# A change to a kernel

A Trainium2 kernel in raw Bass. Each change is traced through the code before it is run; then its result is given, and at the end why.

## The inputs

From the reference program:

~~~python
kernel_name = 'mk_xattn_ffn_d2_seqx_r8_d155b2'
~~~

The reference program's inputs, by name, type and shape:

~~~text
x: float32 [4, 512, 128]
ctx_768: float32 [4, 154, 96]
L0_xattn_Wq: float32 [128, 128]
L0_xattn_bq: float32 [128]
L0_xattn_Wk: float32 [96, 128]
L0_xattn_bk: float32 [128]
L0_xattn_Wv: float32 [96, 128]
L0_xattn_bv: float32 [128]
L0_xattn_Wo: float32 [128, 128]
L0_xattn_bo: float32 [128]
L0_ffn_wg: float32 [128, 8]
L0_ffn_W: float32 [8, 128, 128]
L0_ffn_b: float32 [8, 128]
L1_xattn_Wq: float32 [128, 512]
L1_xattn_Wk: float32 [96, 512]
L1_xattn_Wv: float32 [96, 512]
L1_xattn_Wo: float32 [512, 128]
L1_xattn_bo: float32 [128]
L1_ffn_gate_w: float32 [16, 128]
L1_ffn_bias_e: float32 [16]
L1_ffn_up_w: float32 [16, 64, 128]
L1_ffn_down_w: float32 [16, 128, 64]
L1_ffn_shared_up: float32 [256, 128]
L1_ffn_shared_down: float32 [128, 256]
~~~

## The kernel

This version passes the check below. Parts that the changes do not touch are left out, as marked.

~~~python
from contextlib import ExitStack
import concourse.bass as bass
from concourse import mybir
ALU = mybir.AluOpType
ACT = mybir.ActivationFunctionType
AX = mybir.AxisListType.X
F32 = mybir.dt.float32
BF16 = mybir.dt.bfloat16
U32 = mybir.dt.uint32
P = 128
B = 4
NQ = 512
QT = NQ // P
NK = 154
DC = 96
D = 128
H0, HD0 = 16, 8
GH = 4
CH = 5
ROWS = GH * NK
PAIRS0 = H0 // 2
SCALE0 = HD0 ** -0.5
TERMS = [(0, 0), (0, 1), (0, 2), (1, 0), (1, 1), (2, 0)]
KR = len(TERMS) * 2 * HD0
KM = KR + 2
ODD = 52
PW = 3 * P
# ... lines 28 to 31 left out
FIRST = [128 * j // NK for j in range(CH)]
WIDE = [min(128 * j + 127, ROWS - 1) // NK - FIRST[j] + 1 for j in range(CH)]
E0 = 8
CAP = B * NQ // E0
E1 = 16
NG = 4
HT = 10
RT = 8
UPS = [[0, 1, 2], [3, 4, 5], [6, 7], [8, 9]]
PAD = -1.0e30
HIT = 1.0e30
EPS = 1e-5
def build(nc, x, ctx, wk0, bk0, wv0, bv0, wq0, bq0, wo0, bo0, wg, we, be,
          wq1, wk1, wv1, wo1, bo1, gate_w, bias_e, up_w, down_w, sup_w, sdown_w,
          cf, cb, kones, out):
    qd = nc.dram_tensor("q_parts", [3, P, B, NQ], BF16, kind="Internal").ap()
    kd = nc.dram_tensor("k_parts", [3, P, B, NK], BF16, kind="Internal").ap()
    es = ExitStack()
    with es:
        def sb(name, shape, dt=F32):
            return es.enter_context(nc.sbuf_tensor(name, shape, dt))
# ... lines 53 to 59 left out
        before = cbs[:, P:2 * P]
# ... lines 61 to 94 left out
        qp = sb("qp", [P, 3, NQ], BF16)
        big = sb("big", [P, B * PAIRS0 * NQ // 2])
        qst = big[0:KM, :].bitcast(BF16).rearrange("p (b r n) -> p b r n", b=B, r=PAIRS0)
        keys = sb("keys", [P, B * PAIRS0 * PW // 2])
        kst = keys[0:KM, :].bitcast(BF16).rearrange("p (b r c) -> p b r c", b=B, r=PAIRS0)
        v0 = sb("v0", [P, B, CH, 4, GH, HD0 + 1])
        k1 = sb("k1", [P, B, PAIRS1, 2, NK])
        v1 = sb("v1", [P, B, CH, G1, 2, HD1 + 1])
        mx = sb("mx", [P, QT, H0])
        negm = sb("negm", [H0, NQ], BF16)
        rec0 = sb("rec0", [P, QT, GH])
        hh = keys[:, 0:HT * NQ].rearrange("p (t n) -> p t n", n=NQ)
        mxr = big[:, 0:4 * NQ].rearrange("p (t n) -> p t n", n=NQ)
        rr = big[:, 4 * NQ:9 * NQ].rearrange("p (t n) -> p t n", n=NQ)
        gg = big[:, 9 * NQ:13 * NQ].rearrange("p (t n) -> p t n", n=NQ)
        yT = big[:, 13 * NQ:14 * NQ]
        q1T = big[:, 13 * NQ:14 * NQ].rearrange("p (r n) -> p r n", n=P)
        mx1 = sb("mx1", [P, PAIRS1, 2])
        work = sb("work", [P, 4 * G1 * CH * P])
        s1 = work[:, 0:2 * G1 * CH * P].rearrange("p (t c) -> p t c", t=2)
        pt1 = work[:, 2 * G1 * CH * P:].rearrange("p (t c) -> p t c", t=2)
        rec1 = sb("rec1", [P, G1, GH])
        ao1 = big[:, 14 * NQ:15 * NQ]
        aoT1 = big[:, 15 * NQ:16 * NQ].rearrange("p (c n) -> p c n", n=P)
        qr = work[:, 9 * NQ:10 * NQ]
        nat = work[:, 0:8 * NQ].rearrange("p (t n) -> p t n", n=NQ)
        nat_we = nat[:, 0:2, :].rearrange("p t (e h) -> p (t e) h", h=P)
        nat_up = nat[:, 2:4, :].rearrange("p t (e h) -> p (t e) h", h=P)
        nat_dn = nat[:, 4:6, :].rearrange("p t (e h) -> p (t e) h", h=P)
        nat_sup = nat[:, 6, 0:256].rearrange("p (t h) -> p t h", h=P)
        nat_sdn = nat[:, 6, 256:512].rearrange("p (t h) -> p t h", h=P)
        nat_gw = nat[0:E1, 7, 0:P]
        lsh = sb("lsh", [P, QT, E1])
        lex = sb("lex", [P, QT, E1])
        tick = sb("tick", [P, 2])
        col = sb("col", [P, QT])
        col2 = sb("col2", [P, QT])
        gate = sb("gate", [P, B, QT])
        top = sb("top", [P, QT, 8])
        pin = sb("pin", [P, QT, 16])
        eout = sb("eout", [P, QT, 20])
        pout, gout = eout[:, :, 0:16], eout[:, :, 0:12]
        mk = sb("mk", [P, QT, E0], BF16)
        loc = sb("loc", [P, QT, E0])
        carry = sb("carry", [P, B + 1, E0])
        part = sb("part", [P, QT, P], BF16)
        km = part[:, :, 0:E0]
        c3 = part[:, :, 0:3 * E1].rearrange("p t (s e) -> p t s e", s=3)
        cT = sb("cT", [P, B, NQ], BF16)
        kTf = sb("kTf", [E0, NQ])
        sco = sb("sco", [P, QT, E1])
        scb = sb("scb", [P, QT, E1])
        two = sb("two", [P, QT * NG, 6])
        gin = sb("gin", [P, QT, 12])
        gm = sb("gm", [P, QT, NG])
        ein = sb("ein", [P, QT, 20])
        cw = sb("cw", [P, QT, E1])
        ps = [es.enter_context(nc.psum_tensor(f"ps{n}", [P, 512], F32)) for n in range(8)]
        s = {n: es.enter_context(nc.semaphore(n)) for n in (
            "ld_ctx ld_x ld_cf ld_cb ld_b ld_w0 ld_w1 ld_nat ld_kones zeros padded ones_row kst_free "
            "ctxT_ps ctxT_in pads k0_ps k0_f k0_hi k0_r k0_mid k0_r2 k0_lo k_wr k_st k_st2 c_pad k1_ps k1_lo k1_hi "
            "ctx4_in v_ps0 v_ps1 v0_in v1_in v_ones wt_ps wt_in "
            "q0_ps q0_f q0_hi q0_r q0_mid q0_r2 q0_lo q_wr q_st "
            "a_mp a_mx a_mT a_negm a_nm_st a_s a_exp a_pv a_rec a_nrm a_at a_ate a_op "
            "b_lg b_c b_sh b_ex b_mask b_pre b_loc b_keep b_kT b_kTb b_kTf b_bc b_mx b_mm b_bias b_yT b_y d_yT d_y "
            "c_q1 c_q1e c_qk c_mx c_sub c_tr c_exp c_pv c_rec c_nrm c_at c_ate c_op "
            "d_lg d_ex d_c d_c3 d_cTp d_cT d_up d_cb d_r d_g d_h d_dn out_wr "
            "xb0 xb2 r0 r1 r2 r3").split()}
        for k in range(4):
            for n in ("ln_st", "ln_ag", "ln_ve", "ln_rs", "ln_xn", "ln_xT", "ln_T"):
                s[f"{n}{k}"] = es.enter_context(nc.semaphore(f"{n}{k}"))
        s["ln_Tf1"] = es.enter_context(nc.semaphore("ln_Tf1"))
        s["ln_Tf3"] = es.enter_context(nc.semaphore("ln_Tf3"))
        def full(b, per, n, ring):
            return b * per + max(n + 1 - ring, 0)
        def phases(eng, first, step_a, step_b, step_c, step_d):
            first(0)
            with eng.Fori(1, B) as b:
                first(b)
            for step in (step_a, step_b, step_c, step_d):
                for i in range(QT):
                    step(0, None, i)
                for i in range(QT):
                    step(1, 0, i)
                with eng.Fori(2, B) as b:
                    for i in range(QT):
                        step(b, b - 1, i)
                for i in range(QT):
                    step(None, B - 1, i)
        RESID = {1: ("r0", 1), 2: ("r1", QT), 3: ("r2", QT)}
        block = es.enter_context(nc.Block())
        @block.sync
        def _(sp):
            sp.dma_start(ctxa, ctx.rearrange("b k c -> k b c")[0:P]).then_inc(s["ld_ctx"], 16)
            sp.dma_start(ctxb, ctx.rearrange("b k c -> k b c")[P:NK]).then_inc(s["ld_ctx"], 16)
            sp.dma_start(cfs[:], cf).then_inc(s["ld_cf"], 16)
            sp.dma_start(xs[:], x.rearrange("b (t p) d -> p (b t) d", p=P)).then_inc(s["ld_x"], 16)
            for dst, src in ((bo0s, bo0), (bo1s, bo1), (biases, bias_e)):
                sp.dma_start(dst[:], src.partition_broadcast(P)).then_inc(s["ld_b"], 16)
            sp.dma_start(wq1s[:], wq1).then_inc(s["ld_w1"], 16)
            sp.dma_start(wk1s, wk1).then_inc(s["ld_w1"], 16)
            sp.dma_start(wv1s, wv1).then_inc(s["ld_w1"], 16)
            sp.dma_start(wo1s[:], wo1.rearrange("(c p) n -> p c n", p=P)).then_inc(s["ld_w1"], 16)
            for n, have in enumerate(("k0_hi", "k0_mid", "k0_lo")):
                sp.wait_ge(s[have], 1)
                sp.dma_start(kd[n], kp[:, n, :].rearrange("p (b k) -> p b k", b=B)).then_inc(s["k_wr"], 16)
            sp.wait_ge(s["zeros"], 1)
            sp.wait_ge(s["k_wr"], 48)
            for t, (_, part) in enumerate(TERMS):
                for a in range(2):
                    for odd in range(2):
                        at = (t * 2 + a) * HD0
                        o = odd * ODD + a * NK
                        src = kd[part].rearrange("(r o a d) b k -> o a d b r k", o=2, a=2, d=HD0)[odd, a]
                        for b in range(B // 2):
                            sp.dma_start(kst[at:at + HD0, b, odd:PAIRS0:2, o:o + NK],
                                         src[:, b]).then_inc(s["k_st"], 16)
            sp.dma_start(kst[KR:KM].rearrange("p b (r o) c -> p (b r) (o c)", o=2),
                         kones.bitcast(BF16).unsqueeze(1).broadcast_to([2, B * PAIRS0 // 2, 2 * PW])).then_inc(s["ld_kones"], 16)
            def first(b):
                for n, have in enumerate(("q0_hi", "q0_mid", "q0_lo")):
                    sp.wait_ge(s[have], b + 1)
                    sp.dma_start(qd[n][:, b, :], qp[:, n, :]).then_inc(s["q_wr"], 16)
                sp.wait_ge(s["q_wr"], 48 * b + 48)
                for t, (part, _) in enumerate(TERMS):
                    sp.dma_start(qst[16 * t:16 * t + 16, b, :, :],
                                 qd[part].rearrange("(r q) b n -> q b r n", q=16)[:, b]).then_inc(s["q_st"], 16)
            def step_a(new, old, i):
                if new is not None and i == QT - 1:
                    sp.wait_ge(s["a_negm"], new + 1)
                    for a in range(2):
                        sp.dma_start(qst[KR + a:KR + a + 1, new, :, :],
                                     negm[a:H0:2, :]).then_inc(s["a_nm_st"], 16)
            def nothing(new, old, i):
                pass
            def step_d(new, old, i):
                if old is not None and i == QT - 1:
                    sp.wait_ge(s["r3"], old + 1)
                    sp.dma_start(out.rearrange("(b t p) d -> b p t d", b=B, p=P)[old],
                                 xs[:].rearrange("p (b t) d -> p b t d", b=B)[:, old]).then_inc(s["out_wr"], 16)
            phases(sp, first, step_a, nothing, nothing, step_d)
            sp.wait_ge(s["out_wr"], 16 * B)
        @block.gpsimd
        def _(pool):
            nc.gpsimd.memset(keys[0:KM, :].bitcast(U32), 0).then_inc(s["zeros"], 1)
            nc.gpsimd.memset(k1[:], 0.0).then_inc(s["padded"], 1)
            pool.wait_ge(s["ld_cf"], 16)
            def ln(k, b):
                pool.wait_ge(s[f"ln_ve{k}"], b + 1)
                nc.gpsimd.tensor_tensor(rstd[:, b, :], ve[:, b, :], minus_half, ALU.pow).then_inc(s[f"ln_rs{k}"], 1)
            def add_bias(k, b, bias, done):
                pool.wait_ge(s[f"ln_xn{k}"], QT * b + QT)
                xb = xs[:].rearrange("p (b t) d -> p b t d", b=B)[:, b]
                nc.gpsimd.tensor_tensor(xb, xb, bias[:].unsqueeze(1).broadcast_to([P, QT, D]), ALU.add)\
                    .then_inc(s[done], 1)
            pool.wait_ge(s["ld_b"], 48)
            def first(b):
                ln(0, b)
                pool.wait_ge(s["q0_hi"], b + 1)
                nc.gpsimd.tensor_tensor(qr, qf, qp[:, 0, :], ALU.subtract).then_inc(s["q0_r"], 1)
                pool.wait_ge(s["q0_mid"], b + 1)
                pool.wait_ge(s["q_wr"], 48 * b)
                nc.gpsimd.tensor_tensor(qp[:, 2, :], qr, qp[:, 1, :], ALU.subtract).then_inc(s["q0_lo"], 1)
                add_bias(0, b, bo0s, "xb0")
            def step_a(new, old, i):
                pass
            def step_b(new, old, i):
                if new is not None and i == 0:
                    ln(1, new)
            def step_c(new, old, i):
                if new is not None and i == 0:
                    ln(2, new)
                    add_bias(2, new, bo1s, "xb2")
            def step_d(new, old, i):
                if old is not None:
                    for j in ([0] if i == 0 else []) + ([i + 1] if i + 1 < QT else []):
                        for t in UPS[j]:
                            pool.wait_ge(s["d_r"], HT * old + t + 1)
                            pool.wait_ge(s["d_dn"], HT * old)
                            if t < RT:
                                pool.wait_ge(s["d_g"], RT * old + t + 1)
                            nc.gpsimd.tensor_tensor(hh[:, t, :], gg[:, t % 4, :] if t < RT else rr[:, t % 5, :],
                                                    rr[:, t % 5, :], ALU.mult).then_inc(s["d_h"], 1)
                if new is not None and i == 0:
                    ln(3, new)
            phases(pool, first, step_a, step_b, step_c, step_d)
        @block.scalar
        def _(act):
            for dst, src in ((wk0s[0:DC], wk0), (wk0s[DC:DC + 1], bk0.unsqueeze(0)), (wq0s[:], wq0),
                             (bq0s[:], bq0.unsqueeze(1)), (wv0s[0:DC], wv0), (wv0s[DC:DC + 1], bv0.unsqueeze(0)),
                             (wo0s[:], wo0)):
                act.dma_start(dst, src).then_inc(s["ld_w0"], 16)
            act.dma_start(cbs[:], cb.bitcast(BF16)).then_inc(s["ld_cb"], 16)
            for dst, src in ((wgs[:], wg), (bes[:], be), (nat_we, we.rearrange("e f h -> f e h")),
                             (nat_up, up_w.rearrange("(t u) i h -> (u i) t h", u=2)),
                             (nat_dn.rearrange("p t (u i) -> p t u i", u=2),
                              down_w.rearrange("(t u) d i -> d t u i", u=2)),
                             (nat_sup, sup_w.rearrange("(t p) h -> p t h", p=P)),
                             (nat_sdn, sdown_w.rearrange("d (t i) -> d t i", i=P)), (nat_gw, gate_w)):
                act.dma_start(dst, src).then_inc(s["ld_nat"], 16)
            for n in range(2):
                act.wait_ge(s["ctxT_ps"], n + 1)
                nc.scalar.activation(ctxT[0:DC, n * 2 * NK:(n + 1) * 2 * NK], ps[2 + n][0:DC, 0:2 * NK], ACT.Copy)\
                    .then_inc(s["ctxT_in"], 1)
            act.wait_ge(s["k0_f"], 2)
            nc.scalar.activation(kp[:, 0, :], kf, ACT.Copy).then_inc(s["k0_hi"], 1)
            act.wait_ge(s["k0_r"], 1)
            nc.scalar.activation(kp[:, 1, :], kr, ACT.Copy).then_inc(s["k0_mid"], 1)
            act.wait_ge(s["padded"], 1)
            for n in range(2 * PAIRS1):
                p, h = n // 2, n % 2
                act.wait_ge(s["k1_ps"], n + 1)
                nc.scalar.activation(k1[0:64, 2 * h:2 * h + 2, p, 0, :],
                                     ps[4 + n % 4][0:64, 0:2 * NK].rearrange("p (b k) -> p b k", b=2),
                                     ACT.Copy).then_inc(s["k1_lo"], 1)
            weights = [(weT[:, 0:4, :], 4), (weT[:, 4:8, :], 4), (upT[:, 0:4, :], 4), (upT[:, 4:8, :], 4),
                       (upT[:, 8:10, :], 2), (dnT[:, 0:4, :], 4), (dnT[:, 4:8, :], 4), (dnT[:, 8:10, :], 2)]
            for n, (dst, c) in enumerate(weights):
                act.wait_ge(s["wt_ps"], n + 1)
                nc.scalar.activation(dst, ps[2 + n % 2][:, 0:c * P].rearrange("p (t n) -> p t n", n=P), ACT.Copy)\
                    .then_inc(s["wt_in"], 1)
            act.wait_ge(s["wt_ps"], 9)
            nc.scalar.activation(gateT[:], ps[2][:, 0:E1], ACT.Copy).then_inc(s["wt_in"], 1)
            act.wait_ge(s["zeros"], 1)
            act.wait_ge(s["k_wr"], 48)
            for t, (_, part) in enumerate(TERMS):
                for a in range(2):
                    for odd in range(2):
                        at = (t * 2 + a) * HD0
                        o = odd * ODD + a * NK
                        src = kd[part].rearrange("(r o a d) b k -> o a d b r k", o=2, a=2, d=HD0)[odd, a]
                        for b in range(B // 2, B):
                            act.dma_start(kst[at:at + HD0, b, odd:PAIRS0:2, o:o + NK],
                                          src[:, b]).then_inc(s["k_st2"], 16)
            def lnT_out(k, b):
                act.wait_ge(s[f"ln_xT{k}"], b + 1)
                if k == 0:
                    act.wait_ge(s["q0_ps"], b)
                    nc.scalar.activation(lnTf[:], ps[0][:], ACT.Copy).then_inc(s["ln_T0"], 1)
                    return
                nc.scalar.activation(lnT[:, b, :], ps[0][:], ACT.Copy).then_inc(s[f"ln_T{k}"], 1)
                if k != 2:
                    act.wait_ge(s["b_lg" if k == 1 else "d_lg"], b)
                    nc.scalar.activation(lnTf[:], ps[0][:], ACT.Copy).then_inc(s[f"ln_Tf{k}"], 1)
            def first(b):
                lnT_out(0, b)
                act.wait_ge(s["q0_f"], b + 1)
                act.wait_ge(s["q_wr"], 48 * b)
                nc.scalar.activation(qp[:, 0, :], qf, ACT.Copy).then_inc(s["q0_hi"], 1)
                act.wait_ge(s["q0_r"], b + 1)
                nc.scalar.activation(qp[:, 1, :], qr, ACT.Copy).then_inc(s["q0_mid"], 1)
                act.wait_ge(s["v_ps1"], b + 1)
                for j in range(CH):
                    bank, at = ((6, 0), (6, 256), (7, 0), (7, 256), (6, 128))[j]
                    v = ps[bank][:, at:at + G1 * WIDE[j] * HD1].rearrange("p (g w d) -> p g w d", g=G1, w=WIDE[j])
                    for w in range(WIDE[j]):
                        nc.scalar.activation(v1[:, b, j, :, w, 0:HD1], v[:, :, w, :], ACT.Copy,
                                             scale=winmask[:, j, w:w + 1]).then_inc(s["v1_in"], 1)
            def step_a(new, old, i):
                if old is not None:
                    for n in range(CH * i, CH * i + CH):
                        act.wait_ge(s["a_s"], CH * 4 * old + n + 1)
                        act.wait_ge(s["a_pv"], full(old, CH * 4, n, 4))
                        nc.scalar.activation(pt0[:, n % 4, :], ps[4 + n % 2][:], ACT.Exp, scale=SCALE0)\
                            .then_inc(s["a_exp"], 1)
                    if i == QT - 1:
                        act.wait_ge(s["a_at"], old + 1)
                        nc.scalar.activation(aoT0[:], ps[1][:], ACT.Copy).then_inc(s["a_ate"], 1)
                if new is not None and i == QT - 1:
                    act.wait_ge(s["a_mT"], new + 1)
                    act.wait_ge(s["a_nm_st"], 32 * new)
                    nc.scalar.activation(negm[:], ps[0][0:H0, :], ACT.Copy, scale=-1.0).then_inc(s["a_negm"], 1)
            def step_b(new, old, i):
                if old is not None and i == QT - 1:
                    act.wait_ge(s["b_mm"], E0 * old + E0)
                    act.wait_ge(s["b_y"], old)
                    nc.scalar.activation(yT, ps[6][:], ACT.Copy).then_inc(s["b_yT"], 1)
                if new is None:
                    return
                if i == 0:
                    lnT_out(1, new)
                if i == 1:
                    act.wait_ge(s["b_sh"], new + 1)
                    nc.scalar.activation(lex[:, :, 0:E0], lsh[:, :, 0:E0], ACT.Exp).then_inc(s["b_ex"], 1)
                if i == 3:
                    act.wait_ge(s["b_kT"], new + 1)
                    kt = ps[0][0:E0, 0:256].bitcast(BF16)
                    nc.scalar.activation(cT[:, new, :], ps[0][:, 0:256].bitcast(BF16), ACT.Copy).then_inc(s["b_kTb"], 1)
                    act.wait_ge(s["b_bias"], new)
                    nc.scalar.activation(kTf[:], kt, ACT.Copy).then_inc(s["b_kTf"], 1)
            def step_c(new, old, i):
                def q1_out(b, i):
                    act.wait_ge(s["c_q1"], QT * b + i + 1)
                    act.wait_ge(s["c_qk"], 16 * b + 4 * i)
                    nc.scalar.activation(q1T.rearrange("p r n -> p (r n)"), ps[0][:], ACT.Copy).then_inc(s["c_q1e"], 1)
                def exps(b, i):
                    for u in range(3):
                        n = 3 * i + u
                        c = 512 if u < 2 else 256
                        act.wait_ge(s["c_tr"], 12 * b + n + 1)
                        act.wait_ge(s["c_pv"], full(b, 2 * QT, 2 * i + 1, 4))
                        nc.scalar.activation(pt1[:, i % 2, 512 * u:512 * u + c], ps[4 + n % 2][:, 0:c], ACT.Exp,
                                             scale=SCALE1).then_inc(s["c_exp"], 1)
                if old is not None:
# ... lines 399 to 406 left out
                    if i < QT - 2:
                        q1_out(old, i + 2)
                if new is not None and i == 0:
                    lnT_out(2, new)
            def step_d(new, old, i):
                if old is not None:
                    for j in ([0] if i == 0 else []) + ([i + 1] if i + 1 < QT else []):
                        for t in UPS[j]:
                            act.wait_ge(s["d_up"], HT * old + t + 1)
                            act.wait_ge(s["d_h"], full(old, HT, t, 5))
                            nc.scalar.activation(rr[:, t % 5, :], ps[2 + t % 2][:], ACT.Relu).then_inc(s["d_r"], 1)
                if old is not None and i == QT - 1:
                    act.wait_ge(s["d_dn"], HT * old + HT)
                    act.wait_ge(s["d_y"], old)
# ... lines 421 to 434 left out
        def _(pe):
# ... lines 436 to 438 left out
            for b in range(B):
# ... lines 440 to 442 left out
                if b % 2:
                    last.then_inc(s["ctxT_ps"], 1)
            pe.wait_ge(s["ctxT_in"], 2)
            pe.wait_ge(s["ones_row"], 1)
            pe.wait_ge(s["ld_w0"], 112)
            for n in range(2):
                mm(ps[4 + n][:, 0:2 * NK], wk0s, ctxT[:, n * 2 * NK:(n + 1) * 2 * NK], start=True, stop=True)\
                    .then_inc(s["k0_ps"], 1)
            pe.wait_ge(s["ld_w1"], 64)
            pe.wait_ge(s["k0_f"], 2)
            for n in range(2 * PAIRS1):
                p, h = n // 2, n % 2
                if n >= 4:
                    pe.wait_ge(s["k1_lo"], n - 3)
                    pe.wait_ge(s["k1_hi"], n - 3)
                mm(ps[4 + n % 4][:, 0:2 * NK], wk1s[:, p * P:(p + 1) * P],
                   ctxT[0:DC, h * 2 * NK:(h + 1) * 2 * NK], start=True, stop=True).then_inc(s["k1_ps"], 1)
            pe.wait_ge(s["ld_nat"], 128)
            blocks_of = ([[nat_we[:, 4 * n + e, :] for e in range(4)] for n in range(2)]
# ... lines 462 to 464 left out
                   + [[nat_sdn[:, e, :] for e in range(2)]])
            for n, blocks in enumerate(blocks_of):
                if n >= 2:
                    pe.wait_ge(s["wt_in"], n - 1)
                for e, w in enumerate(blocks):
                    last = nc.tensor.transpose(ps[2 + n % 2][:, e * P:(e + 1) * P], w, ident)
                last.then_inc(s["wt_ps"], 1)
            pe.wait_ge(s["wt_in"], 7)
            nc.tensor.transpose(ps[2][:, 0:E1], nat_gw, ident[0:E1, 0:E1]).then_inc(s["wt_ps"], 1)
            pe.wait_ge(s["k1_lo"], 8)
            pe.wait_ge(s["k1_hi"], 8)
            pe.wait_ge(s["ld_cb"], 16)
            def ln(k, b):
                for i in range(QT):
                    pe.wait_ge(s[f"ln_xn{k}"], QT * b + i + 1)
                    last = nc.tensor.transpose(ps[0][:, i * P:(i + 1) * P], xn[:, i, :], ident)
                last.then_inc(s[f"ln_xT{k}"], 1)
            def first(b):
                pe.wait_ge(s["ln_T0"], b)
                ln(0, b)
                pe.wait_ge(s["ln_T0"], b + 1)
                pe.wait_ge(s["q0_f"], b)
                mm(ps[1][:], wq0s[:], lnTf[:], start=True, stop=True).then_inc(s["q0_ps"], 1)
                pe.wait_ge(s["ctx4_in"], b + 1)
                pe.wait_ge(s["v0_in"], CH * b)
                for j in range(CH):
                    last = mm(ps[4 + j // 4][:, j % 4 * P:j % 4 * P + P], ctx4[:, j * P:(j + 1) * P], wv0s,
                              start=True, stop=True)
                last.then_inc(s["v_ps0"], 1)
                pe.wait_ge(s["v1_in"], 8 * b)
                for j in (0, 4, 1, 2, 3):
                    bank, at = ((6, 0), (6, 256), (7, 0), (7, 256), (6, 128))[j]
                    n = WIDE[j] * HD1
                    rhs = wv1s.rearrange("p (g c) -> p g c", g=G1)[:, :, FIRST[j] * HD1:FIRST[j] * HD1 + n]
                    last = mm(ps[bank][:, at:at + G1 * n].rearrange("p (g c) -> p g c", g=G1),
                              ctx4[0:DC, j * P:(j + 1) * P], rhs, start=True, stop=True)
                last.then_inc(s["v_ps1"], 1)
            PARTS = [[(0, 0)], [(0, P)], [(0, 2 * P), (1, 0)], [(1, P)], [(1, 2 * P)]]
            def step_a(new, old, i):
                def maxima(p):
                    n = PAIRS0 * i + p
                    o = p % 2 * ODD
                    pe.wait_ge(s["a_mx"], full(new, PAIRS0 * QT, n, 2))
                    mm(ps[2 + p % 2][:, 0:2 * NK], qst[0:KR, new, p, i * P:(i + 1) * P],
                       kst[0:KR, new, p, o:o + 2 * NK], start=True, stop=True).then_inc(s["a_mp"], 1)
                def scores(j):
                    n = CH * i + j
                    pe.wait_ge(s["a_exp"], full(old, CH * 4, n, 2))
                    for q, (e, c) in enumerate(PARTS[j]):
                        last = mm(ps[4 + n % 2][:], kst[:, old, 2 * i + e, c:c + P], qst[:, old, 2 * i + e, :],
                                  start=(q == 0), stop=(q == len(PARTS[j]) - 1))
                    last.then_inc(s["a_s"], 1)
                def values(j):
                    n = CH * i + j
                    pe.wait_ge(s["a_exp"], CH * 4 * old + n + 1)
                    if j == 0:
                        pe.wait_ge(s["a_nrm"], full(old, 4, i, 2))
                    for q in range(QT):
                        last = mm(ps[6 + i % 2][:, 36 * q:36 * q + 36], pt0[:, n % 4, q * P:(q + 1) * P],
                                  v0[:, old, j, i].rearrange("p a d -> p (a d)"),
                                  start=(j == 0 and q == 0), stop=(j == CH - 1), skip_group_check=True)
                    last.then_inc(s["a_pv"], 1)
                if new is not None and i == 0:
                    pe.wait_ge(s["q_st"], 96 * new + 96)
                    if old is None:
                        pe.wait_ge(s["k_st"], 16 * 24 * B // 2)
                        pe.wait_ge(s["k_st2"], 16 * 24 * B // 2)
                        pe.wait_ge(s["wt_in"], 9)
                        pe.wait_ge(s["ln_T0"], B)
                        pe.wait_ge(s["q0_f"], B)
                        pe.wait_ge(s["v0_in"], CH * B)
                        pe.wait_ge(s["v1_in"], 8 * B)
                if old is not None and i == 0:
                    pe.wait_ge(s["a_nm_st"], 32 * old + 32)
                    pe.wait_ge(s["ld_kones"], 16)
                    pe.wait_ge(s["v_ones"], B)
                order = [[0, 1], [2, 3], [4, 5], [6], [7]]
                if old is not None:
                    scores(0)
                    scores(1)
                for j in range(CH):
                    if new is not None:
                        for p in order[j]:
                            maxima(p)
                    if old is not None:
                        values(j)
                        if j + 2 < CH:
                            scores(j + 2)
                if i == QT - 1:
                    if old is not None:
                        pe.wait_ge(s["a_nrm"], 4 * old + 4)
                        pe.wait_ge(s["r0"], old)
                        for q in range(QT):
                            last = nc.tensor.transpose(ps[1][:, q * P:(q + 1) * P], ao0[:, q, :], ident)
                        last.then_inc(s["a_at"], 1)
                    if new is not None:
                        pe.wait_ge(s["a_mx"], PAIRS0 * QT * (new + 1))
                        pe.wait_ge(s["a_negm"], new)
                        for q in range(QT):
                            last = nc.tensor.transpose(ps[0][0:H0, q * P:(q + 1) * P], mx[:, q, :], ident)
                        last.then_inc(s["a_mT"], 1)
                    if old is not None:
                        pe.wait_ge(s["a_ate"], old + 1)
                        for q in range(QT):
                            last = mm(ps[1][:, q * P:(q + 1) * P], aoT0[:, q * P:(q + 1) * P], wo0s[:],
                                      start=True, stop=True)
                        last.then_inc(s["a_op"], 1)
            def step_b(new, old, i):
                def spread(e):
                    pe.wait_ge(s["b_mx"], full(old, E0, e, 2))
                    mm(ps[4 + e % 2][:], sel8[:, e, :], cT[:, old, :], start=True, stop=True).then_inc(s["b_bc"], 1)
                if old is not None:
                    if i == 0:
                        pe.wait_ge(s["b_kTb"], old + 1)
                        spread(0)
                        spread(1)
                        pe.wait_ge(s["b_kTf"], old + 1)
                        pe.wait_ge(s["b_yT"], old)
                        mm(ps[6][:], bes[:], kTf[:], start=True, stop=False).then_inc(s["b_bias"], 1)
                    if i < QT - 1:
                        spread(2 * i + 2)
                        spread(2 * i + 3)
                    for e in (2 * i, 2 * i + 1):
# ... lines 588 to 596 left out
                if new is not None:
# ... lines 598 to 618 left out
                    if i == 3:
                        pe.wait_ge(s["b_keep"], new + 1)
                        for q in range(QT):
                            last = nc.tensor.transpose(ps[0][:, 64 * q:64 * q + 64].bitcast(BF16), part[:, q, :], identb)
                        last.then_inc(s["b_kT"], 1)
            def step_c(new, old, i):
                def queries(b, i):
                    pe.wait_ge(s["ln_T2"], b + 1)
                    pe.wait_ge(s["c_q1e"], QT * b + i)
                    for p in range(PAIRS1):
                        last = mm(ps[0][:, p * P:(p + 1) * P], wq1s[:, p * P:(p + 1) * P],
                                  lnT[:, b, i * P:(i + 1) * P], start=True, stop=True)
                    last.then_inc(s["c_q1"], 1)
                def scores(b, i):
                    pe.wait_ge(s["c_q1e"], QT * b + i + 1)
                    for p in range(PAIRS1):
                        n = PAIRS1 * i + p
                        pe.wait_ge(s["c_sub"], full(b, 16, n, 2))
                        mm(ps[2 + p % 2][:, 0:2 * NK], q1T[:, p, :], k1[:, b, p].rearrange("p a k -> p (a k)"),
                           start=True, stop=True).then_inc(s["c_qk"], 1)
                def turn(b, i):
                    pe.wait_ge(s["c_sub"], 16 * b + 4 * i + 4)
                    for u in range(3):
                        n = 3 * i + u
                        pe.wait_ge(s["c_exp"], full(b, 12, n, 2))
                        for c in range(4 if u < 2 else 2):
                            last = nc.tensor.transpose(ps[4 + n % 2][:, c * P:(c + 1) * P],
                                                       s1[:, i % 2, (4 * u + c) * P:(4 * u + c + 1) * P], ident)
                        last.then_inc(s["c_tr"], 1)
                def values(b, i):
                    for g in range(G1):
                        pe.wait_ge(s["c_nrm"], full(b, 2 * QT, 2 * i + g, 2))
                        for j in range(CH):
                            c = CH * g + j
                            pe.wait_ge(s["c_exp"], 12 * b + 3 * i + c // 4 + 1)
                            f, w = FIRST[j], WIDE[j]
                            last = mm(ps[6 + g][:, f * 65:(f + w) * 65], pt1[:, i % 2, c * P:(c + 1) * P],
                                      v1[:, b, j, g, 0:w, :].rearrange("p w d -> p (w d)"),
                                      start=(j == 0), stop=(j == CH - 1), skip_group_check=True)
                        last.then_inc(s["c_pv"], 1)
                if old is not None:
                    if i == 0:
                        pe.wait_ge(s["c_pad"], 1)
                        queries(old, 0)
                        scores(old, 0)
# ... lines 664 to 680 left out
                    last.then_inc(s["c_op"], 1)
                if new is not None and i == 0:
                    if old is None:
                        pe.wait_ge(s["r1"], QT * B)
                    else:
                        pe.wait_ge(s["c_q1e"], QT * old + 3)
                    ln(2, new)
                if new is not None and old is not None and i == 0:
                    pe.wait_ge(s["ln_T2"], new + 1)
            def step_d(new, old, i):
                def up(t):
                    pe.wait_ge(s["d_r"], full(old, HT, t, 2))
                    mm(ps[2 + t % 2][:], upT[:, t, :], lnT[:, old, :], start=True, stop=True).then_inc(s["d_up"], 1)
                    if t < RT:
                        pe.wait_ge(s["d_g"], full(old, RT, t, 2))
                        mm(ps[4 + t % 2][:], sel48[:, t, :], cT[:, old, :], start=True, stop=True).then_inc(s["d_cb"], 1)
# ... lines 697 to 715 left out
                if new is not None:
# ... lines 717 to 727 left out
                    if i == 3:
                        pe.wait_ge(s["d_c3"], new + 1)
                        for q in range(QT):
                            last = nc.tensor.transpose(ps[0][:, 64 * q:64 * q + 64].bitcast(BF16), part[:, q, :], identb)
                        last.then_inc(s["d_cTp"], 1)
            phases(pe, first, step_a, step_b, step_c, step_d)
        @block.vector
        def _(dve):
# ... lines 736 to 738 left out
                def __init__(self, name, base, per):
                    self.sem, self.base, self.per, self.n = s[name], base * per, per, 0
                def __call__(self, ins):
                    self.n += 1
                    ins.then_inc(self.sem, 1)
                    dve.wait_ge(self.sem, self.base + self.n)
                def add(self, ins):
                    self.n += 1
                    ins.then_inc(self.sem, 1)
                def wait(self):
                    dve.wait_ge(self.sem, self.base + self.n)
                def hold(self):
                    self.add(v.memset(tick[:, 1:2], 0.0))
            v.memset(ctxT[DC:DC + 1, :], 1.0).then_inc(s["ones_row"], 1)
            v.memset(ctx4[:, ROWS:CH * P], 0.0)
            v.memset(part[:], 0.0)
            v.memset(pin[:], PAD)
            v.memset(gin[:], PAD)
            v.memset(ein[:], PAD)
            v.memset(carry[:, 0, :], 0.0).then_inc(s["pads"], 1)
            for n in range(2):
                dve.wait_ge(s["k0_ps"], n + 1)
                v.tensor_copy(kf[:, n * 2 * NK:(n + 1) * 2 * NK], ps[4 + n][:, 0:2 * NK]).then_inc(s["k0_f"], 1)
            dve.wait_ge(s["k0_hi"], 1)
            tt(kr, kf, kp[:, 0, :], ALU.subtract).then_inc(s["k0_r"], 1)
            dve.wait_ge(s["k0_mid"], 1)
            tt(kp[:, 2, :], kr, kp[:, 1, :], ALU.subtract).then_inc(s["k0_lo"], 1)
            dve.wait_ge(s["padded"], 1)
            for n in range(2 * PAIRS1):
                p, h = n // 2, n % 2
                dve.wait_ge(s["k1_ps"], n + 1)
                v.tensor_copy(k1[64:P, 2 * h:2 * h + 2, p, 1, :],
                              ps[4 + n % 4][64:P, 0:2 * NK].rearrange("p (b k) -> p b k", b=2)).then_inc(s["k1_hi"], 1)
            dve.wait_ge(s["ld_cf"], 16)
            for b in range(B):
                v.tensor_copy(v0[:, b, :, :, :, HD0], headmask.unsqueeze(2).broadcast_to([P, CH, 4, GH]))
                v.tensor_copy(v1[:, b, :, :, :, HD1], winmask.unsqueeze(2).broadcast_to([P, CH, G1, 2]))\
                    .then_inc(s["v_ones"], 1)
            dve.wait_ge(s["ld_x"], 16)
            dve.wait_ge(s["ctxT_in"], 2)
            dve.wait_ge(s["ones_row"], 1)
            dve.wait_ge(s["ld_w0"], 112)
            dve.wait_ge(s["ld_b"], 48)
            dve.wait_ge(s["pads"], 1)
            def ln(k, b):
                xb = xs[:].rearrange("p (b t) d -> p b t d", b=B)[:, b]
# ... lines 785 to 787 left out
                dve.wait_ge(s[f"ln_xn{k}"], QT * b)
                if k and isinstance(b, int) and b == 0:
                    dve.wait_ge(s[f"ln_xn{k - 1}"], QT * B)
                    dve.wait_ge(s[f"ln_xT{k - 1}"], B)
# ... lines 792 to 804 left out
            def first(b):
                ln(0, b)
                dve.wait_ge(s["v_ps1"], b)
                v.tensor_copy(ctx4[:, 0:ROWS].rearrange("p (a k) -> p a k", a=GH),
                              ctxT[:].rearrange("p (b k) -> p b k", b=B)[:, b].unsqueeze(1)
                              .broadcast_to([DC + 1, GH, NK])).then_inc(s["ctx4_in"], 1)
                dve.wait_ge(s["q0_ps"], b + 1)
                dve.wait_ge(s["q0_r"], b)
                dve.wait_ge(s["q0_hi"], b)
                ts(qf, ps[1][:], bq0s[:], None, ALU.add).then_inc(s["q0_f"], 1)
                dve.wait_ge(s["v_ps0"], b + 1)
                for j in range(CH):
                    src = ps[4 + j // 4][:, j % 4 * P:j % 4 * P + P]
                    tt(v0[:, b, j, :, :, 0:HD0], src.rearrange("p (g a d) -> p g a d", g=4, a=GH),
                       headmask[:, j, :].unsqueeze(1).unsqueeze(3).broadcast_to([P, 4, GH, HD0]), ALU.mult)\
                        .then_inc(s["v0_in"], 1)
            def step_a(new, old, i):
                if new is not None:
                    for p in range(PAIRS0):
                        dve.wait_ge(s["a_mp"], PAIRS0 * QT * new + PAIRS0 * i + p + 1)
                        if p == 0 and i == 0:
                            dve.wait_ge(s["a_mT"], new)
                        v.reduce_max(mx[:, i, 2 * p:2 * p + 2],
                                     ps[2 + p % 2][:, 0:2 * NK].rearrange("p (a k) -> p a k", a=2), AX)\
                            .then_inc(s["a_mx"], 1)
                if old is not None:
                    dve.wait_ge(s["a_pv"], 4 * CH * old + CH * i + CH)
                    o = ps[6 + i % 2][:, 0:QT * 36].rearrange("p (q a d) -> p q a d", q=QT, a=GH)
                    dve.wait_ge(s["a_nrm"], 4 * old + i)
                    v.reciprocal(rec0[:], o[:, :, :, HD0]).then_inc(s["a_rec"], 1)
                    dve.wait_ge(s["a_rec"], 4 * old + i + 1)
                    dve.wait_ge(s["a_at"], old)
                    tt(ao0[:].rearrange("p q (g a d) -> p q g a d", g=4, a=GH)[:, :, i], o[:, :, :, 0:HD0],
                       rec0[:].unsqueeze(3).broadcast_to([P, QT, GH, HD0]), ALU.mult).then_inc(s["a_nrm"], 1)
                    if i == QT - 1:
                        dve.wait_ge(s["a_op"], old + 1)
                        dve.wait_ge(s["xb0"], old + 1)
                        xb = xs[:].rearrange("p (b t) d -> p b (t d)", b=B)[:, old]
                        tt(xb, ps[1][:], xb, ALU.add).then_inc(s["r0"], 1)
            def step_b(new, old, i):
                if old is not None:
                    for j in ([0] if i == 0 else []) + ([i + 1] if i + 1 < QT else []):
                        for e in (2 * j, 2 * j + 1):
                            dve.wait_ge(s["b_bc"], E0 * old + e + 1)
# ... lines 849 to 891 left out
            def step_c(new, old, i):
                def shift(b, i):
                    for p in range(PAIRS1):
                        n = PAIRS1 * i + p
                        dve.wait_ge(s["c_qk"], 16 * b + n + 1)
                        raw = ps[2 + p % 2][:, 0:2 * NK].rearrange("p (a k) -> p a k", a=2)
                        dve.wait_ge(s["c_sub"], full(b, 16, n, 4))
                        v.reduce_max(mx1[:, p, :], raw, AX).then_inc(s["c_mx"], 1)
                        dve.wait_ge(s["c_mx"], 16 * b + n + 1)
                        dve.wait_ge(s["c_tr"], full(b, 12, 3 * i + 2, 6))
                        at = p // 2 * CH * P + p % 2 * 2 * NK
                        tt(s1[:, i % 2, at:at + 2 * NK].rearrange("p (a k) -> p a k", a=2), raw,
                           mx1[:, p, :].unsqueeze(2).broadcast_to([P, 2, NK]), ALU.subtract).then_inc(s["c_sub"], 1)
                if i == 0 and old is None:
                    v.memset(s1.rearrange("p t (g c) -> p t g c", g=G1)[:, :, :, ROWS:CH * P], 0.0)\
                        .then_inc(s["c_pad"], 1)
                if old is not None:
                    if i == 0:
# ... lines 910 to 924 left out
                    tt(xb, ps[1][:, 0:D], xb, ALU.add).then_inc(s["r2"], 1)
                if new is not None and i == 0:
                    ln(2, new)
            def step_d(new, old, i):
                if old is not None:
                    for j in ([0] if i == 0 else []) + ([i + 1] if i + 1 < QT else []):
                        for t in UPS[j]:
                            if t < RT:
# ... lines 933 to 989 left out
def _consts():
    import numpy as np
    cf = np.zeros((P, P + 34), np.float32)
    cf[:, 0:P] = np.eye(P)
    for j in range(CH):
# ... lines 995 to 999 left out
    cf[:, P + 30:] = -0.5
    cb = np.zeros((P, 19 * P), np.float32)
    cb[:, 0:P] = np.eye(P)
    cb[:, P:2 * P] = np.triu(np.ones((P, P)), 1)
# ... lines 1004 to 1006 left out
    for t in range(RT):
        for part in range(3):
            for c in range(P):
                cb[part * E1 + 2 * t + c // 64, (11 + t) * P + c] = 1
    ko = np.zeros((2, 2, PW), np.float32)
    for a in range(2):
        for odd in range(2):
            ko[a, odd, odd * ODD + a * NK:odd * ODD + (a + 1) * NK] = 1
    one = 0x3F80
    return cf, (cb * one).astype(np.uint16), (ko * one).reshape(2, 2 * PW).astype(np.uint16)
_INS = ["x", "ctx_768", "L0_xattn_Wk", "L0_xattn_bk", "L0_xattn_Wv", "L0_xattn_bv", "L0_xattn_Wq", "L0_xattn_bq",
# ... lines 1018 to 1020 left out
def kernel(**inputs):
# ... lines 1022 to 1027 left out
    for name in _INS:
        a = _np.ascontiguousarray(inputs[name])
        arrays[f"in_{name}"] = a
        args.append(nc.dram_tensor(f"in_{name}", a.shape, _mybir.dt.from_np(a.dtype), kind="ExternalInput").ap())
    for name, a in zip(("const_f", "const_b", "const_k"), _consts()):
        arrays[name] = a
        args.append(nc.dram_tensor(name, a.shape, _mybir.dt.from_np(a.dtype), kind="ExternalInput").ap())
    args.append(nc.dram_tensor("out", (B * NQ, D), F32, kind="ExternalOutput").ap())
# ... lines 1036 to 1039 left out
~~~

## The check

Each version is built for the chip and then run in the instruction-level simulator with its race detector on. The run must end, and the outputs must be finite and agree with the reference within bounds. A version can fail by a data race, a semaphore race, a deadlock, NaN or inf, wrong values, a read of memory that it has not written, or a refusal by the build. The simulator fills memory that was never written with NaN and refuses most reads of bytes that still belong to an earlier tile.

## Change 1, to the kernel above

~~~diff
--- before.py
+++ after.py
@@ -152,7 +152,7 @@
         ps = [es.enter_context(nc.psum_tensor(f"ps{n}", [P, 512], F32)) for n in range(8)]
         s = {n: es.enter_context(nc.semaphore(n)) for n in (
             "ld_ctx ld_x ld_cf ld_cb ld_b ld_w0 ld_w1 ld_nat ld_kones zeros padded ones_row kst_free "
-            "ctxT_ps ctxT_in pads k0_ps k0_f k0_hi k0_r k0_mid k0_r2 k0_lo k_wr k_st k_st2 c_pad k1_ps k1_lo k1_hi "
+            "ctxT_ps ctxT_in pads k0_ps k0_f k0_hi k0_r k0_mid k0_r2 k0_lo k_wr k_st c_pad k1_ps k1_lo k1_hi "
             "ctx4_in v_ps0 v_ps1 v0_in v1_in v_ones wt_ps wt_in "
             "q0_ps q0_f q0_hi q0_r q0_mid q0_r2 q0_lo q_wr q_st "
             "a_mp a_mx a_mT a_negm a_nm_st a_s a_exp a_pv a_rec a_nrm a_at a_ate a_op "
@@ -200,15 +200,16 @@
                 sp.dma_start(kd[n], kp[:, n, :].rearrange("p (b k) -> p b k", b=B)).then_inc(s["k_wr"], 16)
             sp.wait_ge(s["zeros"], 1)
             sp.wait_ge(s["k_wr"], 48)
-            for t, (_, part) in enumerate(TERMS):
-                for a in range(2):
-                    for odd in range(2):
-                        at = (t * 2 + a) * HD0
-                        o = odd * ODD + a * NK
-                        src = kd[part].rearrange("(r o a d) b k -> o a d b r k", o=2, a=2, d=HD0)[odd, a]
-                        for b in range(B // 2):
+            def stack_keys(b):
+                for t, (_, part) in enumerate(TERMS):
+                    for a in range(2):
+                        for odd in range(2):
+                            at = (t * 2 + a) * HD0
+                            o = odd * ODD + a * NK
+                            src = kd[part].rearrange("(r o a d) b k -> o a d b r k", o=2, a=2, d=HD0)[odd, a]
                             sp.dma_start(kst[at:at + HD0, b, odd:PAIRS0:2, o:o + NK],
                                          src[:, b]).then_inc(s["k_st"], 16)
+            stack_keys(0)
             sp.dma_start(kst[KR:KM].rearrange("p b (r o) c -> p (b r) (o c)", o=2),
                          kones.bitcast(BF16).unsqueeze(1).broadcast_to([2, B * PAIRS0 // 2, 2 * PW])).then_inc(s["ld_kones"], 16)
             def first(b):
@@ -220,6 +221,9 @@
                     sp.dma_start(qst[16 * t:16 * t + 16, b, :, :],
                                  qd[part].rearrange("(r q) b n -> q b r n", q=16)[:, b]).then_inc(s["q_st"], 16)
             def step_a(new, old, i):
+                if old is None and i == 0:
+                    for b in range(1, B):
+                        stack_keys(b)
                 if new is not None and i == QT - 1:
                     sp.wait_ge(s["a_negm"], new + 1)
                     for a in range(2):
@@ -315,17 +319,6 @@
                     .then_inc(s["wt_in"], 1)
             act.wait_ge(s["wt_ps"], 9)
             nc.scalar.activation(gateT[:], ps[2][:, 0:E1], ACT.Copy).then_inc(s["wt_in"], 1)
-            act.wait_ge(s["zeros"], 1)
-            act.wait_ge(s["k_wr"], 48)
-            for t, (_, part) in enumerate(TERMS):
-                for a in range(2):
-                    for odd in range(2):
-                        at = (t * 2 + a) * HD0
-                        o = odd * ODD + a * NK
-                        src = kd[part].rearrange("(r o a d) b k -> o a d b r k", o=2, a=2, d=HD0)[odd, a]
-                        for b in range(B // 2, B):
-                            act.dma_start(kst[at:at + HD0, b, odd:PAIRS0:2, o:o + NK],
-                                          src[:, b]).then_inc(s["k_st2"], 16)
             def lnT_out(k, b):
                 act.wait_ge(s[f"ln_xT{k}"], b + 1)
                 if k == 0:
@@ -526,9 +519,8 @@
                     last.then_inc(s["a_pv"], 1)
                 if new is not None and i == 0:
                     pe.wait_ge(s["q_st"], 96 * new + 96)
+                    pe.wait_ge(s["k_st"], 16 * 24 * (new + 1))
                     if old is None:
-                        pe.wait_ge(s["k_st"], 16 * 24 * B // 2)
-                        pe.wait_ge(s["k_st2"], 16 * 24 * B // 2)
                         pe.wait_ge(s["wt_in"], 9)
                         pe.wait_ge(s["ln_T0"], B)
                         pe.wait_ge(s["q0_f"], B)
~~~

### Trace

1. The diff, hunk by hunk.
- Semaphore list: the name `k_st2` goes.
- SP prologue: the stacking loop becomes `stack_keys(b)` and only `stack_keys(0)` is called there. It touches `kst` (in `keys`), `kd` and `k_st`.
- SP `step_a`: at `old is None and i == 0` it calls `stack_keys(1)`, `(2)` and `(3)`.
- ACT prologue: the waits on `zeros` and `k_wr` go, with the 48 DMAs for batches 2 and 3.
- PE `step_a`: the two waits at 768 are replaced by `k_st` at `16 * 24 * (new + 1)` for every `new`.

2. Count of increments. One `stack_keys` call has 6 terms x 2 (`a`) x 2 (`odd`) = 24 DMAs, each adding 16, so 384. Four batches give 1536. PE waits: new=0 at 384, new=1 at 768, new=2 at 1152, new=3 at 1536. The last wait equals the total, so none is unreachable. For `step_a(None, 3, i)` `new` is None and no wait is made. A register `new` occurs in `Fori(2, B)`; the form constant * (new + 1) is already built in `PAIRS0 * QT * (new + 1)`, so the expression is of a kind the builder takes.

3. How often do the deferred calls run on SP? `phases` passes `step_a` once in slot a; the other slots get `nothing`, `nothing`, `step_d`. `old is None` holds only for `step(0, None, i)`, with i from 0 to 3, so `i == 0` holds once. The 72 DMAs are issued once, outside the `Fori`, with Python integers 1, 2, 3 as indices.

4. Operands. With t=0, a=0, odd=1: `at`=0, `o`=52, destination `kst[0:8, 1, 1:8:2, 52:206]`, shape 8 x 4 x 154. The source after `[odd, a]` is d b r k, and `src[:, b]` is 8 x 4 x 154. The last a=1, odd=1 case ends at 52+308=360, under PW=384. The last term has `at` = 88, rows 88 to 95, under KR=96. Shapes and queue type match what SP already issued for batches 0 and 1; batches 2 and 3 move to SP, also a hardware-descriptor queue.

5. Could SP stall before batches 1 to 3? After `stack_keys(0)` come the `kones` DMA and `first(0..3)`, whose waits are on `q0_hi`, `q0_mid`, `q0_lo` and `q_wr`. In PE's `first` the printed waits are `ln_T0`, `ln_xn0`, `q0_f`, `ctx4_in`, `v0_in` and `v1_in`; none is on `k_st`. So `first` ends without the keys. SP then issues 72 DMAs with no wait, and only at i=3 waits for `a_negm` >= 1. That needs `a_mT`, which needs PE's maxima for new=0, which need 384 on `k_st`, from DMAs already issued. For new=1 the wait of 768 likewise needs only DMAs issued at i=0. There is no cycle.

6. Was anything ordered by the removed ACT waits? `zeros` guarded the memset of `keys[0:KM, :]` against ACT's DMAs. The remaining writers are all on SP, which still has `sp.wait_ge(s["zeros"], 1)` and `sp.wait_ge(s["k_wr"], 48)` before `stack_keys(0)`; the later calls follow on the same sequencer. ACT still waits for `padded`, and goes on to `lnTf`, `qp` and `v1`. `qp` and `v1` are their own `sb` tensors. `kp` and `lnTf` are declared in lines 61 to 94, left out; an alias there cannot be seen. ACT's later writes of `pt0` follow `a_s`, which follows PE's `k_st` wait, which follows SP's `k_wr` wait, so those keep an order after the `kp` reads.

7. Do DMAs now in flight overlap PE's reads? At new=0 PE reads `kst[0:KR, 0, p, ...]`: batch 0 occupies bf16 elements 0 to 3071 of each row (8 x 384). Batch 1 writes 3072 to 6143, batch 2 6144 to 9215, batch 3 9216 to 12287. These are disjoint. The `kones` DMA writes partitions 96 and 97 and the stacking DMAs stop at partition 95. In `scores(j)` the read is `kst[:, old, ...]`, covering rows 0 to 97; for old=b the PE passed `k_st` at 384*(b+1) in the earlier new=b trip, and `ld_kones` is awaited at `i == 0`. PE order carries this.

8. Is the later reuse of `keys` safe? `hh` covers `keys[:, 0:5120]`, of 6144 words. Pool writes it in `step_d` after `d_r`, which follows PE's work of all earlier phases, including the 1536 wait at new=3. All 96 DMAs have posted by then.

9. Can the wait for 384 be met by the wrong increments? At new=0, batch 0's 24 DMAs and batches 1 to 3 may all be in flight on `k_st`; SP has no `k_st` wait between them. The Trainium skill's DMA page states that completion is not first-in first-out per issuing engine and that two DMAs in flight on one semaphore can fill each other's count. By that statement the 384 is not proof on the chip that every byte of batch 0 has landed. Each DMA here has slowest dim 8, so eight engines post and the sequencer writes the other 8 at once, which makes early filling possible.

10. Does the check count this as a fault? `q_st` gives a measure of its model. In the kernel that passes, SP's `first(b)` issues 6 DMAs on `q_st` for each b without waiting for any `q_st`, and PE first looks at `q_st` in `step_a(0, None, 0)` with `q_st` >= 96, while up to 384 may be coming. The reads `qst[0:KR, new, ...]` depend on it in the same way. Its waits on `q0_hi` and `q_wr` do not cover `q_st` completions. A detector that refused partial counts of one SP queue's DMAs would have refused that `q_st` wait. So the detector evidently credits one queue's increments in issue order. The new `k_st` has one issuer, SP, in batch order 0, 1, 2, 3, so it fits that model; had ACT contributed to `k_st`, two queues would have mixed, but ACT's DMAs are removed.

11. Names. No printed line still uses `k_st2`; the definition, the increments and the wait go together. `part` and `b` in `stack_keys` are local. A use inside the left-out portions (`step_b`, `step_c`, `step_d`, `_consts`, `kernel`) is not visible and is not guessed.

12. Weighing. Counts end at 1536 exactly, no cycle forms, and the written regions are disjoint from those being read. The riskiest new access is PE's read of `kst[0:KR, 0, ...]` while batches 1 to 3 are still in flight; it is closed by `pe.wait_ge(s["k_st"], 16 * 24 * (new + 1))` with all `k_st` increments on the one SP queue in batch order. The remaining exposure is a semaphore race on the partial count, which the `q_st` evidence makes unlikely to be reported. The forecast is that the version will pass.

Verdict before the run: it passes the check (chance of passing: 82 in 100).

### Result

The version failed with a semaphore race.

~~~text
SemaphoreRace: SP (I-183) increments semaphore 124:k_st from 384 to 400 and is not ordered after PE (I-1652)'s wait for it >= 384, which can be met by SP (I-71) (incremented it to 16), SP (I-72) (incremented it to 32), SP (I-73) (incremented it to 48), SP (I-74) (incremented it to 64), SP (I-75) (incremented it to 80), SP (I-76) (incremented it to 96), SP (I-77) (incremented it to 112), SP (I-78) (incremented it to 128), SP (I-79) (incremented it to 144), SP (I-80) (incremented it to 160), SP (I-81) (incremented it to 176), SP (I-82) (incremented it to 192), SP (I-83) (incremented it to 208), SP (I-84) (incremented it to 224), SP (I-85) (incremented it to 240), SP (I-86) (incremented it to 256), SP (I-87) (incremented it to 272), SP (I-88) (incremented it to 288), SP (I-89) (incremented it to 304), SP (I-90) (incremented it to 320), SP (I-91) (incremented it to 336), SP (I-92) (increment
~~~

## Trying a fix

Step 9 found this: `k_st` from 384 to 400 (SP I-183) is batch 1's first increment, unordered with PE I-1652's wait and batch 0's counted increments. The printed list is cut. SP must await each finished batch; `Fori`'s register `new` cannot pick per-batch semaphores.

~~~diff
--- before.py
+++ after.py
@@ -224,4 +224,5 @@
                 if old is None and i == 0:
                     for b in range(1, B):
+                        sp.wait_ge(s["k_st"], 16 * 24 * b)
                         stack_keys(b)
                 if new is not None and i == QT - 1:
~~~

SP now waits for 384, 768 and 1152 before batches 1, 2 and 3, so each later increment follows every increment that PE's earlier wait counted. The total stays 1536. SP waits only for its own issued DMAs, so no cycle forms. The remaining risk is a second fault: ACT's removed `k_wr` wait may have guarded an alias of `kp` in left-out lines. That is unlikely, since the run reached PE's `step_a` wait. Chance of passing: 88 in 100.

The patched version passed the check.

The pass confirms that three SP waits satisfy the check; none was tested alone, and the patched version was not run on a chip. They cure the fault within the change, but batches 1 to 3 are no longer issued back to back. "SP must await each finished batch" is too strong: ordering after PE's wait would also do. The forecast's `kp` alias was a guess at left-out lines.

## Why change 1 failed

The checker accepts an uncounted increment ordered after the wait, or after the increments that the wait counted. Before the change, each key semaphore was awaited at its total, 768.

On a chip, the Trainium skill's DMA page suggests that batch 0 had already landed: the `q_wr` DMAs of `first` use all 16 engines, and a semaphore write follows that engine's earlier writes. `a_nm_st` gives later waits similar cover, if its DMAs use the same eight engines.

The trace in hindsight. Step 10 is wrong: "So the detector evidently credits one queue's increments in issue order." That was inferred from `q_st` passing, and it overrode step 9, which had the right rule: DMAs in flight on one semaphore can fill each other's count. Step 2 had the first threshold and the total, and step 5 noted that SP issues the 72 later DMAs with no wait.

The `q_st` comparison was not like for like: its DMAs use all 16 engines and SP passes a `q_wr` wait between one `b` and the next, whereas the `stack_keys` DMAs use eight engines and no wait stands between the deferred calls. Whether that is why `q_st` passes is not settled by any run or by the printed code.

Step 9 overstated the chip hazard for batch 0. "batch 0's 24 DMAs and batches 1 to 3 may all be in flight" omits `sp.wait_ge(s["q_wr"], 48 * b + 48)`, which SP passes in between. By the same page, step 10's "Its waits on `q0_hi` and `q_wr` do not cover `q_st` completions" is false for the chip: the `q_wr` wait for one `b` covers the `q_st` DMAs of the `b` before it. Step 12 rested on step 10.

To carry over. When a change makes a consumer wait for part of a semaphore's total, check that each later increment is ordered after that wait or after the increments it counts, or give each awaited group its own semaphore. A similar partial wait that passes elsewhere does not establish the checker's rule.
